# A change to a kernel

A Trainium2 kernel in raw Bass. Each change is traced through the code before it is run; then its result is given, and at the end why.

## The inputs

From the reference program:

~~~python
kernel_name = 'mk_gnn_preln_d2_gnn_r8_247c67'
~~~

The reference program's inputs, by name, type and shape:

~~~text
x: float32 [12500, 128]
src: int32 [200000]
dst: int32 [200000]
edge_attr_16: float32 [200000, 16]
L0_gnn_W1: float32 [128, 128]
L0_gnn_w2: float32 [128]
L1_gnn_Wq0: float32 [128, 128]
L1_gnn_bq0: float32 [128]
L1_gnn_Wk0: float32 [128, 128]
L1_gnn_bk0: float32 [128]
L1_gnn_Wv0: float32 [128, 128]
L1_gnn_bv0: float32 [128]
L1_gnn_We0: float32 [16, 128]
L1_gnn_Ws0: float32 [128, 128]
L1_gnn_bs0: float32 [128]
L1_gnn_Wq1: float32 [128, 128]
L1_gnn_bq1: float32 [128]
L1_gnn_Wk1: float32 [128, 128]
L1_gnn_bk1: float32 [128]
L1_gnn_Wv1: float32 [128, 128]
L1_gnn_bv1: float32 [128]
L1_gnn_We1: float32 [16, 128]
L1_gnn_Ws1: float32 [128, 128]
L1_gnn_bs1: float32 [128]
~~~

## The kernel

This version passes the check below. Parts that the changes do not touch are left out, as marked.

~~~python
from contextlib import ExitStack
import concourse.bass as bass
from concourse import mybir
F32 = mybir.dt.float32
I32 = mybir.dt.int32
U32 = mybir.dt.uint32
U16 = mybir.dt.uint16
BF16 = mybir.dt.bfloat16
ALU = mybir.AluOpType
ACT = mybir.ActivationFunctionType
AX = mybir.AxisListType
ds = bass.ds
P = 128
N_NODES = 12500
N_EDGES = 200000
D = 128
HEADS = 8
HEAD_DIM = D // HEADS
EDGE_DIM = 16
NODE_TILES = -(-N_NODES // P)
NODES = NODE_TILES * P
SLOTS = NODE_TILES + 1
J = 4
BLOCKS = -(-N_EDGES // (J * P))
EDGES = BLOCKS * J * P
CHUNKS = -(-BLOCKS * J // P)
EDGE_TILES = CHUNKS * P
ITEMS = BLOCKS + NODE_TILES - 1
U = 8
# ... lines 30 to 35 stand in the diff
TAIL = EDGE_DIM + 1
ACC_W = D + TAIL
HW = HEAD_DIM + 1
BIG = 2.0 ** 100
FAR = 2.0 ** 99
EDGES_B = J * P
LN_EPS = 1e-5
DEN_EPS = 1e-16
assert ITEMS % U == 0 and NODE_TILES % ROWS_B == 0 and BATCHES % 2 == 0
def rolled(eng, total, unroll, lag, step, begin=None, peel=None):
    assert lag <= unroll
    rounds = total // unroll
    peel = rounds if peel is None else peel
    for r in range(peel):
        if begin:
            begin(r)
        for u in range(unroll):
            step(r * unroll + u, u)
    if peel < rounds:
        with eng.Fori(peel, rounds) as r:
            if begin:
                begin(r)
            for u in range(unroll):
                step(r * unroll + u, u)
    for n in range(rounds * unroll, total + lag):
        if begin and n % unroll == 0:
            begin(n // unroll)
        step(n, n % unroll)
def settle(g, eng):
    eng.sem_inc(g.settled, 1)
def has(n, total):
    return not isinstance(n, int) or 0 <= n < total
class Signal:
    def __init__(self, sem):
        self.sem, self.base = sem, 0
    def wait(self, eng, n):
        if isinstance(n, int) and self.base + n + 1 <= 0:
            return
        eng.wait_ge(self.sem, n + (self.base + 1))
# ... lines 75 to 77 left out
def build(nc, t):
    with ExitStack() as ctx:
# ... lines 80 to 82 left out
        g.acc = sb(g, ctx, "acc", [P, SLOTS, ACC_W])
# ... lines 84 to 91 left out
        edge_stage(g, "multi", g.kv_rows, 2 * D, HEADS, 4)
# ... lines 93 to 95 left out
def sb(g, stack, name, shape, dt=F32):
    return stack.enter_context(g.nc.sbuf_tensor(name, shape, dt))
def pb(g, stack, name, shape):
    return stack.enter_context(g.nc.psum_tensor(name, shape, F32))
def sem(g, name):
    return g.ctx.enter_context(g.nc.semaphore(name))
def buffers(g):
    def scratch(name, shape):
        return g.nc.dram_tensor(name, shape, F32, kind="Internal").ap()
    g.pool_rows = scratch("pool_rows", [NODES, D + 2])
    g.kv_rows = scratch("kv_rows", [NODES, 2 * D])
    g.h2_rows = scratch("h2_rows", [NODES, D])
    g.x1_rows = scratch("x1_rows", [NODES, D])
    g.skip1_rows = scratch("skip1_rows", [NODES, D])
# ... lines 110 to 112 left out
    g.parts = {D: g.nc.dram_tensor("query_parts", [SLOTS * P, 3 * D], BF16, kind="Internal").ap()}
    g.query_cols = scratch("query_cols", [SLOTS, ACC_W, P])
    ctx = g.ctx
    g.ident = sb(g, ctx, "ident", [P, P])
# ... lines 117 to 128 left out
def prepare(g):
    nc, t = g.nc, g.t
    ident, tile_base, neg_big, ln_eps = g.ident, g.tile_base, g.neg_big, g.ln_eps
# ... lines 132 to 139 left out
    with ExitStack() as ph:
# ... lines 141 to 194 left out
        def _(pool):
            pool.memset(ident[:], 0.0).then_inc(s_const, 1)
# ... lines 197 to 209 left out
        def _(dve):
# ... lines 211 to 218 left out
            v.tensor_scalar(reset_f[:], edge_q[:, :, 0:P], -BIG, None, ALU.mult).then_inc(s_dve, 1)
# ... lines 220 to 228 left out
            v.tensor_scalar(cand[0:1, 0:BLOCKS], lo[0:1, 1:BLOCKS + 1], -1.0, None, ALU.add).then_inc(s_dve, 1)
# ... lines 230 to 233 left out
            v.scalar_tensor_tensor(out=cnt[0:1, 0:BLOCKS], in0=hi[0:1, 0:BLOCKS], scalar=1.0,
                                   in1=lo[0:1, 0:BLOCKS], op0=ALU.add, op1=ALU.subtract).then_inc(s_dve, 1)
            dve.wait_ge(s_dve, 10)
            v.tensor_tensor_scan(end[0:1, 0:BLOCKS], cnt[0:1, 0:BLOCKS], zeros[0:1, 0:BLOCKS], 0.0,
                                 ALU.add, ALU.add).then_inc(s_dve, 1)
# ... lines 239 to 242 left out
            v.tensor_scalar(shift[0:1, BLOCKS:BLOCKS + 1], end[0:1, BLOCKS - 1:BLOCKS], -1.0,
                            float(NODE_TILES), ALU.mult, ALU.add).then_inc(s_dve, 1)
            dve.wait_ge(s_dve, 12)
            v.tensor_scalar(shift[0:1, 0:BLOCKS], shift[0:1, 0:BLOCKS], 1.0, None, ALU.add).then_inc(s_dve, 1)
# ... lines 247 to 279 left out
            v.scalar_tensor_tensor(out=item_y[:], in0=item_t[:], scalar=2.0, in1=item_b[:],
                                   op0=ALU.mult, op1=ALU.add).then_inc(s_dve, 1)
# ... lines 282 to 284 left out
            v.scalar_tensor_tensor(out=word[:], in0=t4[:, :, 0], scalar=512.0, in1=b4[:, :, 0],
                                   op0=ALU.mult, op1=ALU.add).then_inc(s_dve, 1)
# ... lines 287 to 289 left out
            for k in range(3):
                dve.wait_ge(s_dve, done + 10 + k)
                v.scalar_tensor_tensor(out=word[:], in0=step_y[:, :, k], scalar=float(1 << (16 + 2 * k)),
                                       in1=word[:], op0=ALU.mult, op1=ALU.add).then_inc(s_dve, 1)
# ... lines 294 to 296 left out
            v.tensor_scalar(g.fresh_tile[:], ps_b[:, 0:ITEMS], FAR, None, ALU.mult).then_inc(s_dve, 1)
        @block.tensor
        def _(pe):
            pe.wait_ge(s_const, 11)
            for k in range(2 * CHUNKS):
# ... lines 302 to 304 left out
                nc.tensor.transpose(ps_t[k % 4][:, 0:P], src, ident[:]).then_inc(s_pe, 1)
# ... lines 306 to 314 left out
def rows_of(dram, k):
    return dram.rearrange("(t p) n -> p t n", p=P)[:, ds(k * ROWS_B, ROWS_B), :]
def signals(g):
    g.loaded = [sem(g, f"rows_loaded{k}") for k in range(2)]
    g.loaded2 = [sem(g, f"rows2_loaded{k}") for k in range(2)]
    g.stored = [sem(g, f"rows_stored{k}") for k in range(2)]
# ... lines 321 to 327 left out
def hidden_stage(g):
    nc, t, ident, acc, run_max, ln_eps = g.nc, g.t, g.ident, g.acc, g.run_max, g.ln_eps
    d_in, d_out, D_ = g.loaded, g.stored, g.dense
    s_w, s_wpe, s_wdve = g.weights_loaded, g.weights_turned, g.weights_ready
    V, S_, T_ = nc.vector, nc.scalar, nc.tensor
    with ExitStack() as ph:
        xb = sb(g, ph, "xb0", [P, 2, ROWS_B, D])
        row = sb(g, ph, "row0", [P, 2, ROWS_B, D + 2])
        stat = sb(g, ph, "stat0", [P, 2, ROWS_B, 6])
        agg = sb(g, ph, "agg0", [P, 2, ROWS_B, 2])
        std = sb(g, ph, "std0", [P, 2, ROWS_B])
        rstd = sb(g, ph, "rstd0", [P, 2, ROWS_B])
        hT = sb(g, ph, "hT0", [P, 2, ROWS_B, P])
# ... lines 341 to 346 left out
        ps_h = [pb(g, ph, f"ps_h0{k}", [P, 8 * P]) for k in range(2)]
        ps_z = [pb(g, ph, f"ps_z0{k}", [P, 8 * P]) for k in range(2)]
        block = ph.enter_context(nc.Block())
        @block.sync
        def _(sp):
# ... lines 352 to 354 left out
            def step(n, u):
                if has(n, BATCHES):
                    D_["normal"].wait(sp, n - 2)
                    sp.dma_start(xb[:, u], rows_of(t["x"], n)).then_inc(d_in[u], 16)
                k, v = n - 1, (u - 1) % 2
                if has(k, BATCHES):
                    D_["weighed"].wait(sp, k)
                    sp.dma_start(rows_of(g.pool_rows, k), row[:, v]).then_inc(d_out[v], 16)
            sp.wait_ge(s_wdve, 1)
            sp.dma_start(g.parts[D][NODES:NODES + P, :], zero_rows[:]).then_inc(s_w, 16)
# ... lines 365 to 371 left out
        def _(dve):
# ... lines 373 to 378 left out
            V.tensor_copy(w1T[:], ps_z[0][:, 0:D]).then_inc(s_wdve, 1)
            def step(n, u):
                if has(n, BATCHES):
# ... lines 382 to 384 left out
                    i.then_inc(D_["stats"].sem, 1)
                    D_["stats"].wait(dve, n)
# ... lines 387 to 389 left out
                    i.then_inc(D_["var"].sem, 1)
                    D_["std"].wait(dve, n)
                    V.reciprocal(rstd[:, u], std[:, u]).then_inc(D_["rstd"].sem, 1)
                    if not isinstance(n, int) or n >= 2:
                        dve.wait_ge(d_out[u], (n - 2) * 8 + (16 - 8 * u))
                    D_["rstd"].wait(dve, n)
# ... lines 396 to 398 left out
                    i.then_inc(D_["normal"].sem, 1)
                    D_["normal"].wait(dve, n)
                    V.tensor_scalar(row[:, u, :, 0:D], row[:, u, :, 0:D], 0.0, None, ALU.max)\
                     .then_inc(D_["hidden"].sem, 1)
# ... lines 403 to 412 left out
            V.tensor_scalar(w2b[:], w2b[:], -1.0, None, ALU.mult).then_inc(s_wdve, 1)
# ... lines 414 to 416 left out
        def _(pe):
            pe.wait_ge(s_w, 32)
            T_.transpose(ps_z[0][:, 0:D], w1[:], ident[:]).then_inc(s_wpe, 1)
            pe.wait_ge(s_wdve, 1)
            def step(n, u):
                D_["hidden"].wait(pe, n)
                D_["turned_sb"].wait(pe, n - 2)
                for j in range(ROWS_B):
                    i = T_.transpose(ps_h[u][:, j * P:(j + 1) * P], row[:, u, j, 0:D], ident[:])
                i.then_inc(D_["turned"].sem, 1)
                D_["turned_sb"].wait(pe, n)
                D_["tanh"].wait(pe, n - 2)
                for j in range(ROWS_B):
                    i = T_.matmul(ps_z[u][:, j * P:(j + 1) * P], hT[:, u, j], w1T[:], start=True, stop=True)
                i.then_inc(D_["product"].sem, 1)
# ... lines 432 to 434 left out
            def step(n, u):
                D_["var"].wait(act, n)
                S_.activation(std[:, u], agg[:, u, :, 1], ACT.Sqrt, bias=ln_eps[:]).then_inc(D_["std"].sem, 1)
                D_["turned"].wait(act, n)
                S_.activation(hT[:, u], ps_h[u][:, 0:ROWS_B * P].rearrange("p (j n) -> p j n", n=P), ACT.Copy)\
                  .then_inc(D_["turned_sb"].sem, 1)
                D_["product"].wait(act, n)
                D_["weighed"].wait(act, n - 2)
                S_.activation(th[:, u], ps_z[u][:, 0:ROWS_B * P].rearrange("p (j n) -> p j n", n=P), ACT.Tanh)\
                  .then_inc(D_["tanh"].sem, 1)
# ... lines 445 to 448 left out
    def __init__(self, g, eng, lag=U, ahead=0):
        self.g, self.eng, self.lag, self.ahead = g, eng, lag, ahead
# ... lines 451 to 489 left out
def edge_stage(g, kind, rows, width, heads, ring_blocks):
    nc, t = g.nc, g.t
    V, S_, T_ = nc.vector, nc.scalar, nc.tensor
# ... lines 493 to 500 left out
    with ExitStack() as ph:
# ... lines 502 to 542 left out
        turned = ps_s[:, 0:J * P // 2].bitcast(BF16).rearrange("p (j n) -> p j n", j=J)
# ... lines 544 to 578 left out
        def _(sp):
# ... lines 580 to 585 left out
            def step(n, u):
                b = items.block(u)
                E["scan"].wait(sp, n - U)
                settle(g, sp)
                src = g.resets[ds(b * J, J), :]
                if H > 1:
                    src = src.unsqueeze(1).to_broadcast([J, H, P])
                sp.dma_start(reset[:, u], src).then_inc(g.block_words_loaded[u], 16)
                if not pool_k:
                    E["query"].wait(sp, n - QB)
                    settle(g, sp)
                    sp.dma_start(query[:, u % QB].rearrange("p a c -> p (a c)"),
                                 g.parts[query_w].rearrange("(t p) c -> p t c", p=P)[:, ds(items.tile(u), 1), :]
                                 .rearrange("p t c -> p (t c)")).then_inc(g.query_loaded[u % QB], 16)
                    E["attrT" if multi else "partial"].wait(sp, n - U)
                    settle(g, sp)
                    sp.dma_start(attr[:, u], t["edge_attr_16"].rearrange("(k p) c -> p k c", p=P)[:, ds(b * J, J), :])\
                      .then_inc(g.attrs_loaded[u], 16)
                    E["rel"].wait(sp, n - U)
                    sp.dma_start(dst[:, u], t["dst_rows"][ds(b, 1), :].to_broadcast([P, EDGES_B]))\
                      .then_inc(g.attrs_loaded[u], 16)
            rolled(sp, ITEMS, U, 0, step, items.begin)
        def loaded(eng, sems, base, n, u, per_item=16):
# ... lines 609 to 731 left out
        def _(pe):
            if multi:
                pe.wait_ge(g.w_edge_loaded, 16 * J)
            def step(n, u):
# ... lines 736 to 738 left out
                if has(m2, ITEMS):
# ... lines 740 to 742 left out
                    T_.transpose(ps_a[0:J * H, 0:P], logits(u2), g.ident[:]).then_inc(E["alphaT"].sem, 1)
# ... lines 744 to 756 left out
                if multi and has(n, ITEMS):
# ... lines 758 to 760 left out
                    T_.transpose(ps_s[0:J * EDGE_DIM, 0:P], attr[:, u].rearrange("p j c -> p (j c)"),
                                 g.ident[:]).then_inc(E["attrT"].sem, 1)
# ... lines 763 to 808 left out
        def _(act):
            items = Items(g, act, 0, 4)
            copied = D if single else width
            def distance(k, u, ahead):
# ... lines 813 to 815 left out
                S_.activation(apart[:, k % 2], dst[:, k % U], ACT.Square, scale=-1.0,
                              bias=g.node_ids[:, ds(items.tile(u, -ahead), 1)]).then_inc(E["rel"].sem, 1)
            act.wait_ge(g.w_edge_clear, 1)
            def step(n, u):
# ... lines 820 to 822 left out
                if has(m1, ITEMS):
# ... lines 824 to 826 left out
                    S_.activation(onehot[:, u1], turned, ACT.Copy).then_inc(E["onehot"].sem, 1)
                if n == 0:
                    distance(0, 0, 0)
                if has(n, ITEMS):
                    E["rel"].wait(act, n)
                    E["edge_max"].wait(act, n - U)
                    S_.activation(onehotT[:, u].rearrange("p j n -> p (j n)"), apart[:, u % 2], ACT.Relu,
                                  scale=-1.0, bias=one[:]).then_inc(E["onehotT_sb"].sem, 1)
# ... lines 835 to 840 left out
                if multi and has(m3, ITEMS):
                    E["partial"].wait(act, m3 - 2)
                    E["onehot"].wait(act, m3)
                    S_.activation(onehot32[:, p3], onehot[:, u3], ACT.Copy).then_inc(E["onehot32"].sem, 1)
# ... lines 845 to 855 left out
                if has(m3, ITEMS):
                    E["drop"].wait(act, m3)
                    E["summed"].wait(act, m3 - 4)
                    S_.activation(factor[:, f3], drop[:, p3], ACT.Exp).then_inc(E["factor"].sem, 1)
# ... lines 860 to 881 left out
def dense_stage(g, kind, rows, width, ring_blocks):
    nc, t = g.nc, g.t
    V, S_, T_ = nc.vector, nc.scalar, nc.tensor
# ... lines 885 to 892 left out
    with ExitStack() as ph:
# ... lines 894 to 941 left out
        def landed(eng, sems, base, n, u, per_item=16):
            per = per_item // len(sems)
            eng.wait_ge(sems[u % len(sems)], n * per + (per_item - (u % len(sems)) * per + base))
# ... lines 945 to 971 left out
        def _(dve):
# ... lines 973 to 978 left out
            def step(n, u):
                m1, u1, p1 = n - 1, (u - 1) % U, (u - 1) % 2
                m2, p2, f2 = n - 2, u % 2, (u - 2) % 4
                if has(n, ITEMS):
# ... lines 983 to 985 left out
                    V.tensor_scalar(mask[:, p], dst[:, u], g.node_ids[:, ds(items.tile(u), 1)], BIG,
                                    ALU.not_equal, ALU.mult).then_inc(E["mask"].sem, 1)
# ... lines 988 to 999 left out
                if has(m2, ITEMS):
# ... lines 1001 to 1004 left out
                    V.scalar_tensor_tensor(out=a2, in0=a2, scalar=factor[:, f2], in1=ps_p[p2][:, 0:acc_w],
                                           op0=ALU.mult, op1=ALU.add).then_inc(E["summed"].sem, 1)
# ... lines 1007 to 1013 left out
        def _(pe):
            def step(n, u):
# ... lines 1016 to 1018 left out
                if has(m1, ITEMS):
                    E["low"].wait(pe, m1 - 2)
                    if single:
# ... lines 1022 to 1027 left out
                        T_.matmul(ps_s[p1][:], cols_tail[:, u1 % QB], edge_tail[:, u1], start=False, stop=True)\
                          .then_inc(E["score"].sem, 1)
                    else:
                        E["rows"].wait(pe, m1)
                        settle(g, pe)
                        for j in range(J):
                            i = T_.transpose(ps_s[p1][:, j * P:(j + 1) * P],
                                             row[:, u1, j, D + 1:D + 2].to_broadcast([P, P]), g.ident[:])
                        i.then_inc(E["score"].sem, 1)
                if single and has(n, ITEMS):
# ... lines 1038 to 1040 left out
                    for j in range(J):
                        i = T_.transpose(ps_r[u % 2][:, j * P:(j + 1) * P], row[:, u, j, 0:D], g.ident[:])
                    i.then_inc(E["rowT"].sem, 1)
                if has(m3, ITEMS):
# ... lines 1045 to 1047 left out
                    for j in range(J):
                        i = T_.matmul(ps_p[p3][:, 0:acc_w], probT[:, p3, j], row[:, u3, j, 0:acc_w],
                                      start=(j == 0), stop=(j == J - 1))
                    i.then_inc(E["partial"].sem, 1)
                if has(m2, ITEMS):
# ... lines 1053 to 1055 left out
                    for j in range(J):
                        i = T_.transpose(ps_t[p2][:, j * P:(j + 1) * P], prob[:, p2, j * P:(j + 1) * P], g.ident[:])
                    i.then_inc(E["probT"].sem, 1)
            rolled(pe, ITEMS, U, 3, step)
        @block.scalar
        def _(act):
            items = Items(g, act, 0)
            def step(n, u):
                m2, p2, f2 = n - 2, u % 2, (u - 2) % 4
                if has(m2, ITEMS):
# ... lines 1066 to 1068 left out
                    S_.activation(prob[:, p2], masked[:, p2], ACT.Exp, bias=low[:, p2], scale=-1.0)\
# ... lines 1070 to 1072 left out
                    S_.activation(factor[:, f2], start[:, p2], ACT.Exp, bias=low[:, p2], scale=-1.0)\
                      .then_inc(E["factor"].sem, 1)
                if has(n, ITEMS):
# ... lines 1076 to 1078 left out
                    S_.activation(row[:, u, :, 0:copied], in_ring(items, u, 0, copied), ACT.Copy)\
                      .then_inc(E["rows"].sem, 1)
                    if single:
# ... lines 1082 to 1084 left out
                        S_.activation(rowT[:, u % 2], ps_r[u % 2][:], ACT.Copy).then_inc(E["rowT_sb"].sem, 1)
            rolled(act, ITEMS, U, 2, step, items.begin)
# ... lines 1087 to 1092 left out
def waits_of_buffer(eng, sems, base, n, u):
    eng.wait_ge(sems[u], n * 8 + (16 - 8 * u + base))
def norm_front(g, dve, n, u, x, stat, agg, std, rstd, out, free):
    V, D_ = g.nc.vector, g.dense
    for j in range(ROWS_B):
        i = V.bn_stats(stat[:, u, j], x[:, u, j])
    i.then_inc(D_["stats"].sem, 1)
    D_["stats"].wait(dve, n)
    settle(g, dve)
    for j in range(ROWS_B):
        i = V.bn_aggr(agg[:, u, j], stat[:, u, j])
    i.then_inc(D_["var"].sem, 1)
    D_["std"].wait(dve, n)
    V.reciprocal(rstd[:, u], std[:, u]).then_inc(D_["rstd"].sem, 1)
    free()
    D_["rstd"].wait(dve, n)
    for j in range(ROWS_B):
        i = V.tensor_scalar(out[:, u, j, 0:D], x[:, u, j], agg[:, u, j, 0:1], rstd[:, u, j:j + 1],
                            ALU.subtract, ALU.mult)
    i.then_inc(D_["normal"].sem, 1)
    D_["normal"].wait(dve, n)
    V.tensor_scalar(out[:, u, :, 0:D], out[:, u, :, 0:D], 0.0, None, ALU.max).then_inc(D_["hidden"].sem, 1)
def split(g, dve, n, x, parts):
    V, D_ = g.nc.vector, g.dense
    part, rest = D_["part"], D_["rest"]
    V.tensor_copy(parts[:, :, 0], x).then_inc(part.sem, 1)
    for k in range(2):
        part.wait(dve, n * 2 + k)
        V.tensor_tensor(out=x, in0=x, in1=parts[:, :, k], op=ALU.subtract).then_inc(rest.sem, 1)
        rest.wait(dve, n * 2 + k)
        V.tensor_copy(parts[:, :, k + 1], x).then_inc((part if k == 0 else D_["query_done"]).sem, 1)
def bump(g, *used, per_tile=()):
    for k in used:
        g.dense[k].base += BATCHES * (ROWS_B if k in per_tile else 2 if k in ("part", "rest") else 1)
def row_of(vector, n=D):
    return vector.rearrange("(a n) -> a n", a=1)
def project_stage(g):
# ... lines 1130 to 1245 stand in the diff
    V, S_, T_ = nc.vector, nc.scalar, nc.tensor
    D_ = g.dense
    loaded = [sem(g, f"skip_loaded{k}") for k in range(2)]
    stored = [sem(g, f"h2_stored{k}") for k in range(2)]
    s_w, s_wpe, s_wdve = sem(g, "fold_loaded"), sem(g, "fold_turned"), sem(g, "fold_ready")
    with ExitStack() as ph:
        skip = sb(g, ph, "skip2", [P, 2, ROWS_B, D])
        x1 = sb(g, ph, "x12", [P, 2, ROWS_B, D])
        den = sb(g, ph, "den2", [P, 2, ROWS_B, HEADS])
        h = sb(g, ph, "h2", [P, 2, ROWS_B, D])
        hT = sb(g, ph, "hT2", [P, ROWS_B, P])
        qT = sb(g, ph, "qT2", [P, ROWS_B, P])
        main = sb(g, ph, "query_main", [P, 2, ROWS_B, P])
        tail = sb(g, ph, "query_tail", [TAIL, 2, ROWS_B, P])
        wq = sb(g, ph, "wq2", [P, D])
        ws = sb(g, ph, "ws2", [P, D])
        wk = sb(g, ph, "wk2", [P, D])
        we = sb(g, ph, "we2", [EDGE_DIM, D])
        bq = sb(g, ph, "bq2", [P, 1])
        bs = sb(g, ph, "bs2", [P, D])
        folded = sb(g, ph, "folded", [P, ACC_W])
        ps_h = pb(g, ph, "ps_h2", [P, 8, P])
        ps_q = pb(g, ph, "ps_q2", [P, 8, P])
        ps_z = pb(g, ph, "ps_z2", [P, 8, P])
        ps_c = pb(g, ph, "ps_c2", [P, 8, P])
        block = ph.enter_context(nc.Block())
        halves = ((0, 4), (4, ROWS_B))
        def flat(x, a, b):
            return x[:, a:b].rearrange("p j n -> p (j n)")
        @block.sync
        def _(sp):
            for dest, src in ((wq[:], t["L1_gnn_Wq1"]), (ws[:], t["L1_gnn_Ws1"]), (wk[:], t["L1_gnn_Wk1"]),
                              (we[:], t["L1_gnn_We1"]), (bs[:], row_of(t["L1_gnn_bs1"]).to_broadcast([P, D])),
                              (bq[:], t["L1_gnn_bq1"].rearrange("(n a) -> n a", a=1)),
                              (folded[:, ACC_W - 1:ACC_W], t["L1_gnn_bk1"].rearrange("(n a) -> n a", a=1))):
                sp.dma_start(dest, src).then_inc(s_w, 16)
            def step(n, u):
                if has(n, BATCHES):
                    D_["product_read"].wait(sp, n - 2)
                    if not isinstance(n, int) or n >= 2:
                        sp.wait_ge(stored[u], (n - 2) * 32 + (64 - 32 * u))
                    sp.dma_start(skip[:, u], rows_of(g.skip1_rows, n)).then_inc(loaded[u], 16)
                    sp.dma_start(x1[:, u], rows_of(g.x1_rows, n)).then_inc(loaded[u], 16)
                k, v = n - 1, (u - 1) % 2
                if has(k, BATCHES):
                    D_["hidden"].wait(sp, k)
                    sp.dma_start(rows_of(g.h2_rows, k), h[:, v]).then_inc(stored[v], 16)
                    D_["product_read"].wait(sp, k)
                    sp.dma_start(rows_of(g.skip2_rows, k), x1[:, v]).then_inc(stored[v], 16)
                    D_["query_done"].wait(sp, k)
                    tiles = g.query_cols[ds(k * ROWS_B, ROWS_B), :, :].rearrange("t c n -> c t n")
                    sp.dma_start(tiles[0:D], main[:, v]).then_inc(stored[v], 16)
                    sp.dma_start(tiles[D:ACC_W], tail[:, v]).then_inc(stored[v], 16)
            rolled(sp, BATCHES, 2, 1, step)
            for v in range(2):
                sp.wait_ge(stored[v], 64 * BATCHES // 2)
        @block.vector
        def _(dve):
            dve.wait_ge(s_wpe, 1)
            V.tensor_copy(folded[:, 0:D], ps_z[:, 0])
            V.tensor_copy(folded[:, D:D + EDGE_DIM], ps_z[:, 1, 0:EDGE_DIM])
            V.tensor_scalar(bq[:], bq[:], -D ** -0.5, None, ALU.mult).then_inc(s_wdve, 1)
            def step(n, u):
                if has(n, BATCHES):
                    dve.wait_ge(loaded[u], n * 16 + (32 - 16 * u))
                    sums = acc[:, ds(n * ROWS_B, ROWS_B), 0:HEADS * HW]\
                        .rearrange("p t (h c) -> p t h c", h=HEADS)
                    V.tensor_scalar(den[:, u], sums[:, :, :, HEAD_DIM], DEN_EPS, None, ALU.add).then_inc(D_["den"].sem, 1)
                    D_["den"].wait(dve, n)
                    V.reciprocal(den[:, u], den[:, u]).then_inc(D_["extra"].sem, 1)
                    if not isinstance(n, int) or n >= 2:
                        dve.wait_ge(stored[u], (n - 2) * 32 + (64 - 32 * u))
                    D_["turned"].wait(dve, n - 2)
                    D_["extra"].wait(dve, n)
                    V.tensor_tensor(out=h[:, u].rearrange("p t (h c) -> p t h c", h=HEADS),
                                    in0=sums[:, :, :, 0:HEAD_DIM],
                                    in1=den[:, u].unsqueeze(3).to_broadcast([P, ROWS_B, HEADS, HEAD_DIM]),
                                    op=ALU.mult)\
                     .then_inc(D_["acc_read"].sem, 1)
                    D_["acc_read"].wait(dve, n)
                    V.tensor_tensor(out=h[:, u], in0=h[:, u], in1=skip[:, u], op=ALU.add)\
                     .then_inc(D_["x_sum"].sem, 1)
                    D_["x_sum"].wait(dve, n)
                    V.tensor_scalar(h[:, u], h[:, u], 0.0, None, ALU.max).then_inc(D_["hidden"].sem, 1)
                    V.tensor_tensor(out=x1[:, u], in0=x1[:, u],
                                    in1=bs[:].unsqueeze(1).to_broadcast([P, ROWS_B, D]), op=ALU.add)\
                     .then_inc(D_["weighed"].sem, 1)
                k, v = n - 1, (u - 1) % 2
                if has(k, BATCHES):
                    D_["weighed"].wait(dve, k)
                    D_["product"].wait(dve, k)
                    V.tensor_tensor(out=x1[:, v], in0=x1[:, v], in1=ps_z[:, 0:ROWS_B], op=ALU.add)\
                     .then_inc(D_["product_read"].sem, 1)
            rolled(dve, BATCHES, 2, 1, step)
        @block.tensor
        def _(pe):
            pe.wait_ge(s_w, 112)
            T_.transpose(ps_z[:, 0], wk[:], ident[:])
            T_.transpose(ps_z[:, 1, 0:EDGE_DIM], we[:], ident[0:EDGE_DIM, 0:EDGE_DIM]).then_inc(s_wpe, 1)
            pe.wait_ge(s_wdve, 1)
            def step(n, u):
                D_["hidden"].wait(pe, n)
                D_["turned_sb"].wait(pe, n - 1)
                for j in range(ROWS_B):
                    i = T_.transpose(ps_h[:, j], h[:, u, j], ident[:])
                i.then_inc(D_["turned"].sem, 1)
                D_["turned_sb"].wait(pe, n)
                D_["query_done"].wait(pe, n - 1)
                for a, b in halves:
                    i = T_.matmul(flat(ps_q, a, b), wq[:], flat(hT, a, b), start=True, stop=True)
                i.then_inc(D_["q_turned"].sem, 1)
                D_["product_read"].wait(pe, n - 1)
                for j in range(ROWS_B):
                    i = T_.matmul(ps_z[:, j], hT[:, j], ws[:], start=True, stop=True)
                i.then_inc(D_["product"].sem, 1)
                D_["q_turned_sb"].wait(pe, n)
                for a, b in halves:
                    T_.matmul(flat(ps_c, a, b), folded[:, 0:D], flat(qT, a, b), start=True, stop=True)
                    i = T_.matmul(flat(ps_q, a, b)[0:TAIL], folded[:, D:ACC_W], flat(qT, a, b), start=True, stop=True)
                i.then_inc(D_["folded"].sem, 1)
            rolled(pe, BATCHES, 2, 0, step)
        @block.scalar
        def _(act):
            act.wait_ge(s_wdve, 1)
            def step(n, u):
                if has(n, BATCHES):
                    D_["turned"].wait(act, n)
                    D_["product"].wait(act, n - 1)
                    S_.activation(hT[:], ps_h[:, 0:ROWS_B], ACT.Copy).then_inc(D_["turned_sb"].sem, 1)
                k, v = n - 1, (u - 1) % 2
                if has(k, BATCHES):
                    D_["folded"].wait(act, k)
                    if not isinstance(k, int) or k >= 2:
                        act.wait_ge(stored[v], (k - 2) * 32 + (64 - 32 * v))
                    S_.activation(main[:, v], ps_c[:, 0:ROWS_B], ACT.Copy)
                    S_.activation(tail[:, v], ps_q[0:TAIL, 0:ROWS_B], ACT.Copy).then_inc(D_["query_done"].sem, 1)
                if has(n, BATCHES):
                    D_["q_turned"].wait(act, n)
                    S_.activation(qT[:], ps_q[:, 0:ROWS_B], ACT.Identity, bias=bq[:], scale=-D ** -0.5)\
                      .then_inc(D_["q_turned_sb"].sem, 1)
# ... lines 1386 to 1388 left out
def output_stage(g):
    nc, t, ident, acc = g.nc, g.t, g.ident, g.acc
    V, S_, T_ = nc.vector, nc.scalar, nc.tensor
    D_ = g.dense
    loaded = [sem(g, f"rest_loaded{k}") for k in range(2)]
    stored = [sem(g, f"out_stored{k}") for k in range(2)]
    s_w = sem(g, "output_weights_loaded")
    evac = D_["product_read"]
    with ExitStack() as ph:
        rest = sb(g, ph, "rest", [P, 2, ROWS_B, D])
        sums = sb(g, ph, "sums", [P, 2, ROWS_B, ACC_W])
        den = sb(g, ph, "den3", [P, 2, ROWS_B])
# ... lines 1401 to 1404 left out
        ps_h = pb(g, ph, "ps_h3", [P, 8, P])
        ps_t = pb(g, ph, "ps_tail", [P, 8, P])
        ps_z = [pb(g, ph, f"ps_z3{k}", [P, 512]) for k in range(4)]
        block = ph.enter_context(nc.Block())
        @block.sync
        def _(sp):
# ... lines 1411 to 1413 left out
            def step(n, u):
                if has(n, BATCHES):
                    if not isinstance(n, int) or n >= 2:
                        waits_of_buffer(sp, stored, 0, n - 2, u)
                    sp.dma_start(rest[:, u], rows_of(g.skip2_rows, n)).then_inc(loaded[u], 16)
                k, v = n - 1, (u - 1) % 2
                if has(k, BATCHES):
                    evac.wait(sp, k * ROWS_B + (ROWS_B - 1))
                    sp.dma_start(rows_of(t["out"], k), rest[:, v]).then_inc(stored[v], 16)
            rolled(sp, BATCHES, 2, 1, step)
            for v in range(2):
                sp.wait_ge(stored[v], 16 * BATCHES // 2)
        @block.vector
        def _(dve):
            def step(n, u):
                if has(n, BATCHES):
                    D_["turned"].wait(dve, n - 2)
                    V.tensor_copy(sums[:, u], acc[:, ds(n * ROWS_B, ROWS_B), :]).then_inc(D_["acc_read"].sem, 1)
                    D_["acc_read"].wait(dve, n)
                    V.tensor_scalar(den[:, u].unsqueeze(2), sums[:, u, :, ACC_W - 1:ACC_W], DEN_EPS, None, ALU.add)\
                     .then_inc(D_["den"].sem, 1)
                    D_["den"].wait(dve, n)
                    V.reciprocal(den[:, u], den[:, u]).then_inc(D_["extra"].sem, 1)
                k, v = n - 1, (u - 1) % 2
                if has(k, BATCHES):
                    waits_of_buffer(dve, loaded, 0, k, v)
                    D_["extra"].wait(dve, k)
                    for j in range(ROWS_B):
                        D_["product"].wait(dve, k * ROWS_B + j)
                        V.scalar_tensor_tensor(out=rest[:, v, j], in0=ps_z[j % 4][:, 0:D],
                                               scalar=den[:, v, j:j + 1], in1=rest[:, v, j],
                                               op0=ALU.mult, op1=ALU.add).then_inc(evac.sem, 1)
            rolled(dve, BATCHES, 2, 1, step)
        @block.tensor
        def _(pe):
            pe.wait_ge(s_w, 48)
            def step(n, u):
                D_["acc_read"].wait(pe, n)
                D_["turned_sb"].wait(pe, n - 1)
                for j in range(ROWS_B):
                    T_.transpose(ps_h[:, j], sums[:, u, j, 0:D], ident[:])
                    i = T_.transpose(ps_t[0:TAIL, j], sums[:, u, j, D:ACC_W], ident[:])
                i.then_inc(D_["turned"].sem, 1)
                D_["turned_sb"].wait(pe, n)
                for j in range(ROWS_B):
                    evac.wait(pe, n * ROWS_B + (j - 3))
                    T_.matmul(ps_z[j % 4][:, 0:D], sT[:, j], wv[:], start=True, stop=False)
                    T_.matmul(ps_z[j % 4][:, 0:D], tT[:, j], wt[:], start=False, stop=True)\
                      .then_inc(D_["product"].sem, 1)
            rolled(pe, BATCHES, 2, 0, step)
        @block.scalar
        def _(act):
            def step(n, u):
                D_["turned"].wait(act, n)
                D_["product"].wait(act, n * ROWS_B - 1)
                S_.activation(sT[:], ps_h[:, 0:ROWS_B], ACT.Copy)
                S_.activation(tT[:], ps_t[0:TAIL, 0:ROWS_B], ACT.Copy).then_inc(D_["turned_sb"].sem, 1)
# ... lines 1471 to 1487 left out
    a.update(x=x, src_columns=columns, dst=dst.reshape(EDGE_TILES, P), dst_rows=dst_rows, edge_attr_16=ea,
             edge_cols=edge_cols)
# ... lines 1490 to 1501 left out
~~~

## The check

Each version is built for the chip and then run in the instruction-level simulator with its race detector on. The run must end, and the outputs must be finite and agree with the reference within bounds. A version can fail by a data race, a semaphore race, a deadlock, NaN or inf, wrong values, a read of memory that it has not written, or a refusal by the build. The simulator fills memory that was never written with NaN and refuses most reads of bytes that still belong to an earlier tile.

## Change 1, to the kernel above

~~~diff
--- before.py
+++ after.py
@@ -30,6 +30,7 @@
 PACK = 4
 GROUPS = ITEMS // PACK
 QB = 4
+XB = 3
 PAD_DST = NODES - 1
 ROWS_B = 7
 BATCHES = NODE_TILES // ROWS_B
@@ -1130,116 +1131,160 @@
     nc, t, ident, acc = g.nc, g.t, g.ident, g.acc
     V, S_, T_ = nc.vector, nc.scalar, nc.tensor
     D_ = g.dense
-    loaded = [sem(g, f"x_loaded{k}") for k in range(2)]
-    stored = [sem(g, f"kv_stored{k}") for k in range(2)]
+    loaded = [sem(g, f"x_loaded{k}") for k in range(XB)]
+    stored = [sem(g, f"kv_stored{k}") for k in range(XB)]
     s_w, s_wdve = sem(g, "project_weights_loaded"), sem(g, "project_weights_ready")
     evac = D_["product_read"]
     with ExitStack() as ph:
-        xb = sb(g, ph, "xb1", [P, 2, ROWS_B, D])
-        pooled = sb(g, ph, "pooled", [P, ROWS_B, D])
+        xb = sb(g, ph, "xb1", [P, XB, ROWS_B, D])
         den = sb(g, ph, "den1", [P, 2, ROWS_B])
         stat = sb(g, ph, "stat1", [P, 2, ROWS_B, 6])
         agg = sb(g, ph, "agg1", [P, 2, ROWS_B, 2])
         std = sb(g, ph, "std1", [P, 2, ROWS_B])
         rstd = sb(g, ph, "rstd1", [P, 2, ROWS_B])
+        drift = sb(g, ph, "drift1", [P, 2, ROWS_B])
         h = sb(g, ph, "h1", [P, 2, ROWS_B, D])
         hT = sb(g, ph, "hT1", [P, ROWS_B, P])
-        out = sb(g, ph, "out1", [P, 2, ROWS_B, 4 * D])
-        parts = sb(g, ph, "parts1", [P, 2, ROWS_B, 3, D], BF16)
+        out = sb(g, ph, "out1", [P, XB, ROWS_B, 4 * D])
+        parts = sb(g, ph, "parts1", [P, XB, ROWS_B, 3, D], BF16)
         w = sb(g, ph, "w_qkvs", [P, 4, D])
         bias = sb(g, ph, "b_qkvs", [P, 4, D])
         ps_h = pb(g, ph, "ps_h1", [P, 8, P])
-        ps_z = [pb(g, ph, f"ps_z1{k}", [P, 512]) for k in range(4)]
+        ps_z = [pb(g, ph, f"ps_z1{k}", [P, 512]) for k in range(6)]
         block = ph.enter_context(nc.Block())
+        def all_stored(eng, n):
+            eng.wait_ge(stored[n % XB], (n // XB + 1) * 64)
         @block.sync
         def _(sp):
             for k, name in enumerate(("q", "k", "v", "s")):
                 sp.dma_start(w[:, k], t[f"L1_gnn_W{name}0"]).then_inc(s_w, 16)
                 sp.dma_start(bias[:, k], row_of(t[f"L1_gnn_b{name}0"]).to_broadcast([P, D])).then_inc(s_w, 16)
-            def step(n, u):
+            def load(n):
+                if n >= XB:
+                    all_stored(sp, n - XB)
+                sp.dma_start(xb[:, n % XB], rows_of(t["x"], n)).then_inc(loaded[n % XB], 16)
+            load(0)
+            load(1)
+            for n in range(BATCHES + 2):
+                if has(n + 2, BATCHES) and n < 1:
+                    load(n + 2)
                 if has(n, BATCHES):
-                    D_["normal"].wait(sp, n - 2)
-                    if not isinstance(n, int) or n >= 2:
-                        waits_of_stores(sp, n - 2, u)
-                    sp.dma_start(xb[:, u], rows_of(t["x"], n)).then_inc(loaded[u], 16)
-                k, v = n - 1, (u - 1) % 2
+                    D_["x_sum"].wait(sp, n)
+                    sp.dma_start(rows_of(g.x1_rows, n), xb[:, n % XB]).then_inc(stored[n % XB], 16)
+                k = n - 1
                 if has(k, BATCHES):
-                    D_["x_sum"].wait(sp, k)
-                    sp.dma_start(rows_of(g.x1_rows, k), xb[:, v]).then_inc(stored[v], 16)
                     evac.wait(sp, k * ROWS_B + (ROWS_B - 1))
-                    sp.dma_start(rows_of(g.kv_rows, k), out[:, v, :, D:3 * D]).then_inc(stored[v], 16)
-                    sp.dma_start(rows_of(g.skip1_rows, k), out[:, v, :, 3 * D:4 * D]).then_inc(stored[v], 16)
+                    sp.dma_start(rows_of(g.kv_rows, k), out[:, k % XB, :, D:3 * D]).then_inc(stored[k % XB], 16)
+                    sp.dma_start(rows_of(g.skip1_rows, k), out[:, k % XB, :, 3 * D:4 * D]).then_inc(stored[k % XB], 16)
+                k = n - 2
+                if has(k, BATCHES):
                     D_["query_done"].wait(sp, k)
                     sp.dma_start(rows_of(g.parts[D][0:NODES], k),
-                                 parts[:, v].rearrange("p t a c -> p t (a c)")).then_inc(stored[v], 16)
-            def waits_of_stores(eng, n, u):
-                eng.wait_ge(stored[u], n * 32 + (64 - 32 * u))
-            rolled(sp, BATCHES, 2, 1, step)
-            for v in range(2):
-                sp.wait_ge(stored[v], 64 * BATCHES // 2)
+                                 parts[:, k % XB].rearrange("p t a c -> p t (a c)")).then_inc(stored[k % XB], 16)
+                    if has(k + XB, BATCHES):
+                        load(k + XB)
+            for v in range(XB):
+                sp.wait_ge(stored[v], 64 * len(range(v, BATCHES, XB)))
         @block.vector
         def _(dve):
             dve.wait_ge(s_w, 128)
             V.tensor_scalar(w[:, 0], w[:, 0], HEAD_DIM ** -0.5, None, ALU.mult)
             V.tensor_scalar(bias[:, 0], bias[:, 0], HEAD_DIM ** -0.5, None, ALU.mult).then_inc(s_wdve, 1)
             dve.wait_ge(s_wdve, 1)
-            def step(n, u):
+            def rest(n, k):
+                D_["part"].wait(dve, n * 2 + k)
+                q = out[:, n % XB, :, 0:D]
+                V.tensor_tensor(out=q, in0=q, in1=parts[:, n % XB, :, k], op=ALU.subtract)\
+                 .then_inc(D_["rest"].sem, 1)
+            for n in range(BATCHES + 2):
+                u, k = n % 2, n - 1
                 if has(n, BATCHES):
-                    waits_of_buffer(dve, loaded, 0, n, u)
-                    sums = acc[:, ds(n * ROWS_B, ROWS_B), :]
+                    sums = acc[:, n * ROWS_B:(n + 1) * ROWS_B, :]
                     V.tensor_scalar(den[:, u].unsqueeze(2), sums[:, :, D:D + 1], 1e-30, None, ALU.max)\
                      .then_inc(D_["den"].sem, 1)
                     D_["den"].wait(dve, n)
                     V.reciprocal(den[:, u], den[:, u]).then_inc(D_["extra"].sem, 1)
+                    dve.wait_ge(loaded[n % XB], (n // XB + 1) * 16)
                     D_["extra"].wait(dve, n)
-                    V.tensor_tensor(out=pooled[:], in0=sums[:, :, 0:D],
-                                    in1=den[:, u].unsqueeze(2).to_broadcast([P, ROWS_B, D]), op=ALU.mult)\
-                     .then_inc(D_["acc_read"].sem, 1)
-                    D_["acc_read"].wait(dve, n)
-                    V.tensor_tensor(out=xb[:, u], in0=xb[:, u], in1=pooled[:], op=ALU.add)\
-                     .then_inc(D_["x_sum"].sem, 1)
+                    for j in range(ROWS_B):
+                        i = V.scalar_tensor_tensor(out=xb[:, n % XB, j], in0=sums[:, j, 0:D], scalar=den[:, u, j:j + 1],
+                                                   in1=xb[:, n % XB, j], op0=ALU.mult, op1=ALU.add)
+                    i.then_inc(D_["x_sum"].sem, 1)
                     D_["x_sum"].wait(dve, n)
-                    norm_front(g, dve, n, u, xb, stat, agg, std, rstd, h,
-                               lambda: D_["turned"].wait(dve, n - 2))
-                k, v = n - 1, (u - 1) % 2
+                    for j in range(ROWS_B):
+                        i = V.bn_stats(stat[:, u, j], xb[:, n % XB, j])
+                    i.then_inc(D_["stats"].sem, 1)
+                    D_["stats"].wait(dve, n)
+                    for j in range(ROWS_B):
+                        i = V.bn_aggr(agg[:, u, j], stat[:, u, j])
+                    i.then_inc(D_["var"].sem, 1)
+                if has(k - 1, BATCHES):
+                    rest(k - 1, 1)
+                if has(n, BATCHES):
+                    D_["std"].wait(dve, n)
+                    V.reciprocal(rstd[:, u], std[:, u]).then_inc(D_["rstd"].sem, 1)
+                    D_["rstd"].wait(dve, n)
+                    D_["hidden"].wait(dve, n - 2)
+                    V.scalar_tensor_tensor(out=drift[:, u], in0=agg[:, u, :, 0], scalar=-1.0, in1=rstd[:, u],
+                                           op0=ALU.mult, op1=ALU.mult).then_inc(D_["normal"].sem, 1)
                 if has(k, BATCHES):
-                    if not isinstance(k, int) or k >= 2:
-                        dve.wait_ge(stored[v], (k - 2) * 32 + (64 - 32 * v))
+                    if k >= XB:
+                        all_stored(dve, k - XB)
                     for j in range(ROWS_B):
                         D_["product"].wait(dve, k * ROWS_B + j)
-                        V.tensor_tensor(out=out[:, v, j], in0=ps_z[j % 4][:],
+                        V.tensor_tensor(out=out[:, k % XB, j], in0=ps_z[(k * ROWS_B + j) % 6][:],
                                         in1=bias[:].rearrange("p a n -> p (a n)"), op=ALU.add)\
                          .then_inc(evac.sem, 1)
-                    evac.wait(dve, k * ROWS_B + (ROWS_B - 1))
-                    split(g, dve, k, out[:, v, :, 0:D], parts[:, v])
-            rolled(dve, BATCHES, 2, 1, step)
+                    rest(k, 0)
         @block.tensor
         def _(pe):
             pe.wait_ge(s_wdve, 1)
-            def step(n, u):
+            for n in range(BATCHES):
                 D_["hidden"].wait(pe, n)
                 D_["turned_sb"].wait(pe, n - 1)
                 for j in range(ROWS_B):
-                    i = T_.transpose(ps_h[:, j], h[:, u, j], ident[:])
+                    i = T_.transpose(ps_h[:, j], h[:, n % 2, j], ident[:])
                 i.then_inc(D_["turned"].sem, 1)
                 D_["turned_sb"].wait(pe, n)
                 for j in range(ROWS_B):
-                    evac.wait(pe, n * ROWS_B + (j - 3))
-                    T_.matmul(ps_z[j % 4][:], hT[:, j], w[:].rearrange("p a n -> p (a n)"),
+                    i = n * ROWS_B + j
+                    evac.wait(pe, i - 6)
+                    T_.matmul(ps_z[i % 6][:], hT[:, j], w[:].rearrange("p a n -> p (a n)"),
                               start=True, stop=True).then_inc(D_["product"].sem, 1)
-            rolled(pe, BATCHES, 2, 0, step)
         @block.scalar
         def _(act):
-            def step(n, u):
+            def part(n, k):
+                if k:
+                    D_["rest"].wait(act, n * 2 + k - 1)
+                else:
+                    evac.wait(act, n * ROWS_B + (ROWS_B - 1))
+                    if n >= XB:
+                        all_stored(act, n - XB)
+                S_.activation(parts[:, n % XB, :, k], out[:, n % XB, :, 0:D], ACT.Copy)\
+                  .then_inc((D_["part"] if k < 2 else D_["query_done"]).sem, 1)
+            for n in range(BATCHES + 2):
+                u, k = n % 2, n - 1
+                if has(k - 1, BATCHES):
+                    part(k - 1, 1)
                 if has(n, BATCHES):
                     D_["var"].wait(act, n)
                     S_.activation(std[:, u], agg[:, u, :, 1], ACT.Sqrt, bias=g.ln_eps[:])\
                       .then_inc(D_["std"].sem, 1)
+                    D_["normal"].wait(act, n)
+                    D_["turned"].wait(act, n - 2)
+                    for j in range(ROWS_B):
+                        i = S_.activation(h[:, u, j], xb[:, n % XB, j], ACT.Relu, bias=drift[:, u, j:j + 1],
+                                          scale=rstd[:, u, j:j + 1])
+                    i.then_inc(D_["hidden"].sem, 1)
+                if has(k - 1, BATCHES):
+                    part(k - 1, 2)
+                if has(n, BATCHES):
                     D_["turned"].wait(act, n)
                     D_["product"].wait(act, n * ROWS_B - 1)
                     S_.activation(hT[:], ps_h[:, 0:ROWS_B], ACT.Copy).then_inc(D_["turned_sb"].sem, 1)
-            rolled(act, BATCHES, 2, 0, step)
-    bump(g, "acc_read", "x_sum", "stats", "var", "std", "rstd", "normal", "hidden", "turned", "turned_sb",
+                if has(k, BATCHES):
+                    part(k, 0)
+    bump(g, "x_sum", "stats", "var", "std", "rstd", "normal", "hidden", "turned", "turned_sb",
          "product", "product_read", "query_done", "part", "rest", "den", "extra", per_tile=("product", "product_read"))
 def fold_stage(g):
     nc, t, ident, acc = g.nc, g.t, g.ident, g.acc
~~~

### Trace

1. Hunks in diff order.
- `XB = 3` is a new constant.
- `loaded` and `stored` grow from 2 to 3 semaphores each.
- `xb`, `out` and `parts` get XB slots. `pooled` goes and `drift` [P,2,7] arrives.
- `ps_z` grows from 4 to 6 banks.
- SP becomes a straight loop over `BATCHES + 2` with `load(n)`. The parts store moves two batches behind.
- DVE folds pooled and add into `scalar_tensor_tensor`, inlines the norm, drops `settle` and the normalising ops, and calculates `drift`. `rest` is interleaved.
- PE uses `i % 6` and `evac.wait(pe, i - 6)`.
- ACT now writes `h` with Relu and makes the bf16 `parts`.
- `bump` loses `acc_read`.

2. Sizes. NODE_TILES = 98, ROWS_B = 7, BATCHES = 14. `ps_h` [P,8,P] takes 4096 B, two banks, and the six `ps_z` tiles take one bank each. Eight banks is exactly PSUM's 16 KiB. `fold_stage` holds four two-bank tensors, also eight, so no global PSUM tensor stands beside them. In SBUF, `xb` is 10752 B, `out` 43008, `parts` 16128, `h` 7168, `hT` 3584, `w` and `bias` 4096, and small ones under 1 KiB. That is about 85 KB, up about 19.7 KB. `acc` is 99*145*4 = 57420 B. The sum is near 143 KB before the global buffers in left-out lines, so a full total cannot be formed. The gap to about 208 KiB is wide.

3. SP loads. Before the loop come loads 0 and 1, and n=0 adds load 2. At n=2, k=0 gives `load(3)`; at n=12, k=10 gives `load(13)`; k=11 would give 14, which `has` stops. Each batch is loaded once. `load(3)` waits `stored[0] >= 64`, the four stores of batch 0 (x1, kv, skip1, parts). Can another increment fill that count? Batch 3's first store on `stored[0]` follows `load(3)` on SP, so 64 means only batch 0. The final waits are 64*5, 64*5 and 64*4 for batches {0,3,..,12}, {1,..,13} and {2,..,11}, which match. `loaded[n % XB]` has one DMA in flight, and `(n // XB + 1) * 16` gives 16 for n=2 and 32 for n=3.

4. Who still reads `xb[0]` when load 3 overwrites it? After `x_sum`, the readers are the x1 store (in `stored`), `bn_stats` on DVE, and now ACT's Relu. The parts store waits `query_done(0)`, incremented by `part(0,2)`, which stands behind Relu 0 on the strict-FIFO ACT queue. ACT had also waited `var(0)`, behind `bn_stats`. All three are covered.

5. DVE front. `in0=sums[:, j, 0:D]`, `scalar=den[:, u, j:j+1]` and `in1=xb[:, n % XB, j]` are [P,128], [P,1], [P,128], all fp32 in SBUF and starting at partition 0. That is legal and does not match the different-quadrant hazard. The `loaded` and `extra` waits precede it. `x_sum` comes on the last j and is awaited before `bn_stats`; `stats` is awaited before `bn_aggr`. Does losing `settle` matter? It only increments `g.settled`, and no printed line waits on that. The data order comes from `D_["stats"].wait(dve, n)`, which stays.

6. `rstd` and `drift` have a new reader on ACT. `drift[u]` is rewritten after `hidden.wait(dve, n - 2)`. `rstd[u]` is rewritten before that wait: can Relu n-2 still be reading it? DVE first waits `std(n)`, whose Sqrt stands behind Relu n-2 in ACT's FIFO, so the read is over. `agg[u]` is rewritten by `bn_aggr` n: Sqrt n-2 was seen through `std(n-2)`, and the drift read of n-2 precedes DVE's own awaited `x_sum(n)`. `std[u]` on ACT: ACT waited `normal(n-2)`, behind the reciprocal that read it. The drift op reads `rstd` after the `rstd` wait, and `agg` through var then std.

7. ACT front. Relu waits `normal(n)`, which covers drift, rstd and x_sum, and `turned(n-2)`, which frees `h[u]`. The value is relu(x*rstd - mean*rstd), the old normalisation followed by max 0. Scale and bias as [P,1] pointers are what the Trainium skill's ScalarE page allows. `hidden` comes once per batch on the last of seven in-order instructions. PE waits `hidden(n)` before its transposes.

8. PE and banks. For n=1, i runs 7..13; i=7 goes to bank 1 after `evac(1)`, and DVE reads `(k*7+j) % 6`, the same index. i=97 goes to bank 1 after `evac(91)`. The first six waits name tiles before this stage and ask for no new evacuation. `hT` is rewritten after `product(7n-1)`, the last matmul of the batch before. `ps_h` is guarded by `turned_sb(n-1)`. No two engines meet in one bank.

9. Part and rest counts. ACT order: n=1 part(0,0)→1; n=2 part(0,1)→2, part(0,2)→query_done 1, part(1,0)→3; n=3 part(1,1)→4. DVE: n=1 rest(0,0)→1; n=2 rest(0,1)→2, rest(1,0)→3. The waits `n*2+k` and `n*2+k-1`, plus one, name these values. Totals are 28, 28 and 14, which is what `bump` adds. At n=15 rest(13,1), part(13,1) and part(13,2) close the sequence. `acc_read` is not incremented here and not bumped, so fold's base holds.

10. `out` and `parts` reuse. At k=3 DVE waits `all_stored(dve, 0)` before writing `out[0]`. That covers the kv and skip1 reads directly, and ACT's q reads through query_done and the parts store. ACT's part(3,0) waits `all_stored(act, 0)`. `rest` writes columns 0:D while DMAs read D:4D, which are disjoint. rest(k,0) has no `evac` wait of its own, but ACT incremented part only after `evac.wait(act, n * ROWS_B + (ROWS_B - 1))`, so the adds have landed.

11. Deadlock, middle trip n=5. DVE: var(5); rest(3,1) needs part(3,1), first in ACT's trip 5, which needs rest(3,0) from DVE trip 4. Next std(5) needs var(5) only. Drift 5, then ACT Relu 5; part(3,2) needs rest(3,1), done. ACT then waits turned(5) and product(34). PE's tile 34 needs `evac(28)`, in DVE's trip-5 tail, which is reached after drift 5 without turned(5). DVE's tail also needs stores of batch 1, the last issued in SP trip 3. rest(4,0) needs part(4,0), at the end of ACT trip 5, after evac(34). Load 6 comes in SP trip 5 and needs query_done(3), evac(34) and the stores of batch 3, none depending on DVE trip 6. No cycle forms. Trip 0 has only the front parts, and trips 14 and 15 only tails.

12. Weighing. No fault was found. Residual risk lies in unprinted global SBUF buffers and in the dropped `settle`. The riskiest new access is `rstd[:, u]` overwritten by DVE while ACT uses it as scale, closed by `D_["std"].wait(dve, n)` with ACT's FIFO order. The forecast is that the run ends with matching values.

Verdict before the run: it passes the check (chance of passing: 88 in 100).

### Result

The version passed the check. It also gave the right result on a Trainium2 chip.

## Why change 1 passed

A near version failed with a data race:

~~~text
PsumBankConflict: PSUM bank conflict (core 0): PE WRITE(ps_z10) and the earlier DVE READ(ps_z10) both use PSUM bank 2, partitions 0-31, and nothing orders them: the earlier instruction is DVE instruction #3412 and engine PE is only synchronized with DVE instructions through #3411.
Prior Instruction I-60093 : DVE TensorTensor wait:S[dense_product]>=19 out=[dt.float32@out1_set+2048:[[10752, 128], [1, 512]]] in=[dt.float32@ps_z10_set:[[512, 128], [1, 512]], dt.float32@b_qkvs_set:[[512, 128], [1, 512]]] op=AluOpType.add  update:S[dense_product_read]++1
[cut]
~~~

From that version to this one:

~~~diff
--- before.py
+++ after.py
@@ -1151,5 +1151,5 @@
         bias = sb(g, ph, "b_qkvs", [P, 4, D])
         ps_h = pb(g, ph, "ps_h1", [P, 8, P])
-        ps_z = [pb(g, ph, f"ps_z1{k}", [P, 512]) for k in range(4)]
+        ps_z = [pb(g, ph, f"ps_z1{k}", [P, 512]) for k in range(6)]
         block = ph.enter_context(nc.Block())
         def all_stored(eng, n):
@@ -1233,5 +1233,5 @@
                     for j in range(ROWS_B):
                         D_["product"].wait(dve, k * ROWS_B + j)
-                        V.tensor_tensor(out=out[:, k % XB, j], in0=ps_z[j % 4][:],
+                        V.tensor_tensor(out=out[:, k % XB, j], in0=ps_z[(k * ROWS_B + j) % 6][:],
                                         in1=bias[:].rearrange("p a n -> p (a n)"), op=ALU.add)\
                          .then_inc(evac.sem, 1)
@@ -1248,6 +1248,7 @@
                 D_["turned_sb"].wait(pe, n)
                 for j in range(ROWS_B):
-                    evac.wait(pe, n * ROWS_B + (j - 4))
-                    T_.matmul(ps_z[j % 4][:], hT[:, j], w[:].rearrange("p a n -> p (a n)"),
+                    i = n * ROWS_B + j
+                    evac.wait(pe, i - 6)
+                    T_.matmul(ps_z[i % 6][:], hT[:, j], w[:].rearrange("p a n -> p (a n)"),
                               start=True, stop=True).then_inc(D_["product"].sem, 1)
         @block.scalar
~~~

The easiest place to break is reuse of the `ps_z` banks across a batch boundary, because a batch has 7 tiles and 7 is not a multiple of the ring. In this version the bank is `ps_z[i % 6]` with `i = n * ROWS_B + j`, and `evac.wait(pe, i - 6)` names exactly the tile that last used it. DVE reads with the same index, `(k * ROWS_B + j) % 6`.

The near version used `ps_z[j % 4]` with `evac.wait(pe, n * ROWS_B + (j - 4))`. At n=1, j=0 this waits for tile 3, but bank `ps_z10` was last read for tile 4 (n=0, j=4). The message shows this: `out1_set+2048` is j=4, counted in elements, and PE is synchronized through #3411 while the reader is #3412, one short. j=1 and j=2 are short as well (tiles 4 and 5 awaited, 5 and 6 needed); j=3 is not. The kernel before the change kept `j % 4` safe with `j - 3`.

The deciding rule, that PE and DVE accesses to one bank and quadrant must be ordered, comes from the message and from the Trainium skill's PSUM page.

The trace in hindsight. The forecast was right. Step 8 decided it: it recounts i=7 to bank 1 after `evac(1)` and i=97 to bank 1 after `evac(91)`, both correct. The 19.7 KB growth, the four stores of 16, the 28, 28 and 14 counts, and the trip-5 tiles 28 and 34 all recount. Step 12 ranked `rstd[:, u]` as the riskiest access, while the near version broke at the bank ring; step 8 had closed that ring. The SBUF total in step 2 rested on left-out lines; the build settles it. The pass also settles the dropped `settle` for the checker, and the chip run gave the right result.

To carry over. When a PSUM ring or its wait distance changes and the tiles per batch are not a multiple of the ring, check at the batch boundary that the awaited tile is the bank's last reader. In that case an index that restarts each batch needs a different distance from a running one.
